# A change to a kernel

A Trainium2 kernel in raw Bass. Each change is traced through the code before it is run; then its result is given, and at the end why.

## The inputs

From the reference program:

~~~python
kernel_name = 'mk_xattn_ffn_d2_seqx_r8_4cc5ed'
~~~

The reference program's inputs, by name, type and shape:

~~~text
x: float32 [32, 128, 128]
ctx_1024: float32 [32, 128, 128]
mask_BxSxS2_ik1: int32 [32, 128, 128]
L0_xattn_Wq: float32 [128, 128]
L0_xattn_Wk: float32 [128, 128]
L0_xattn_Wv: float32 [128, 128]
L0_xattn_Wo: float32 [128, 128]
L0_ffn_W1: float32 [512, 128]
L0_ffn_b1: float32 [512]
L0_ffn_W2: float32 [128, 512]
L0_ffn_b2: float32 [128]
L1_xattn_Wq: float32 [128, 128]
L1_xattn_bq: float32 [128]
L1_xattn_Wk: float32 [32, 128]
L1_xattn_bk: float32 [32]
L1_xattn_Wv: float32 [32, 128]
L1_xattn_bv: float32 [32]
L1_xattn_Wo: float32 [128, 128]
L1_xattn_bo: float32 [128]
L1_xattn_ln_g: float32 [128]
L1_xattn_ln_b: float32 [128]
L1_ffn_wg_red: float32 [16, 128]
L1_ffn_wg: float32 [8, 16]
L1_ffn_w1: float32 [8, 128, 512]
L1_ffn_b1: float32 [8, 512]
L1_ffn_w2: float32 [8, 512, 128]
L1_ffn_b2: float32 [8, 128]
~~~

## The kernel

This version passes the check below. Parts that the changes do not touch are left out, as marked.

~~~python
from contextlib import ExitStack
from functools import partial
import numpy as np
import concourse.bass as bass
from concourse import mybir
ALU = mybir.AluOpType
ACT = mybir.ActivationFunctionType
AX = mybir.AxisListType
F32 = mybir.dt.float32
BF16 = mybir.dt.bfloat16
F16 = mybir.dt.float16
I32 = mybir.dt.int32
B, S, D = 32, 128, 128
HEADS, DK = 16, 8
# ... lines 15 to 20 left out
PAIR = 2 * S
PAIRS = B // 2
BODY = 6
AHEAD = 8
START = -4
EARLY = 8
NB = (B - AHEAD) // BODY
QSLOT = (0, 0, 1, 0, 1, 2)
KSLOT = (0, 1, 0, 2, 1, 0)
SLOTS = len(QSLOT)
FIRST_SLOTS, LAST_SLOTS = (0, 2), (1, 4, 3, 5)
ONES = float(np.uint32(0x3F803F80).view(np.float32))
STRIDE = 8
MAXROW = SLOTS
TILE = 64
# ... lines 36 to 42 stand in the diff
RW = 2 * D + 4
SCORE_AT, TOKEN_AT = 2 * D, 2 * D + 1
TOKENS = B * S
BLOCKS = B + EXPERTS - 1
# ... lines 47 to 52 left out
def build(nc, a, out):
    ctx = ExitStack()
    with ctx:
        def sb(name, shape, dt=F32):
            return ctx.enter_context(nc.sbuf_tensor(name, shape, dt))
        sems = {}
        def sem(name):
            if name not in sems:
                sems[name] = ctx.enter_context(nc.semaphore(name))
            return sems[name]
        def count(value):
            return max(value, 0) if isinstance(value, int) else value
        SCORE = ctx.enter_context(nc.psum_tensor("score", [128, 2, 512], F32))
        SCORET = ctx.enter_context(nc.psum_tensor("scoreT", [128, 2, 512], F32))
        bank = [SCORE[:, 0, :], SCORE[:, 1, :], SCORET[:, 0, :], SCORET[:, 1, :]]
        bank += [ctx.enter_context(nc.psum_tensor(f"bank{i}", [128, 512], F32)) for i in range(4, 8)]
        PVOUT = bank[4]
        MAXT = bank[7][:, 264:328].bitcast(BF16)
        XNT, VAL = bank[5][:, 0:PAIR], bank[5][:, PAIR:2 * PAIR]
        HEADED = bank[4][:, PAIR:PAIR + HEADS * HALF]
        QK = bank[6]
# ... lines 74 to 77 left out
        XR = sb("XR", [128, B, RW])
        X = XR[:, :, D:2 * D]
        LX = XR[:, :, D - EXPERTS:2 * D]
        LOGITS = XR[:, :, D - EXPERTS:D]
        eye = sb("eye", [128, 128])
        eyeb = sb("eyeb", [128, 128], BF16)
# ... lines 84 to 87 left out
        cosT = sb("cosT", [128, 128])
        sinT = sb("sinT", [128, 128])
        W0 = sb("W0", [128, 6, 128])
# ... lines 91 to 116 left out
        xmv = sb("xmv", [128, B, 2])
        xrs = sb("xrs", [128, B])
        powers = sb("powers", [128, 9])
        xn = sb("xn", [128, 2, 128])
# ... lines 121 to 123 left out
        rotA = [sb(f"rotA{i}", [128, PAIR]) for i in range(2)]
        rotB = [sb(f"rotB{i}", [128, PAIR]) for i in range(2)]
        full = [sb(f"full{i}", [128, PAIR]) for i in range(2)]
        rest = [sb(f"rest{i}", [128, PAIR]) for i in range(2)]
        pieces = [sb(f"pieces{i}", [128, 2 * 3, PAIR], BF16) for i in range(3)]
        stack = [sb(f"stack{i}", [128, HEADS // 2, 2, PAIR], BF16) for i in range(3)]
        Qs = [s[:, :, 0, :] for s in stack]
        Ks = [s[:, :, 1, :] for s in stack]
        Vc = sb("Vc", [128, BODY, HEADS * VCOL])
# ... lines 133 to 179 left out
        blank = sb("blank", [128, EXPERTS, RW])
        zero = blank[:, 0, 0:2 * D]
        nothing = blank[:, 0, 0:PAIR // 2].bitcast(BF16)
# ... lines 183 to 185 left out
        base = sb("base", [1, BLOCKS], I32)
        ends = sb("ends", [1, EXPERTS], I32)
        expert = sb("expert", [1, BLOCKS], I32)
        before = sb("before", [128, 128], F16)
        onesh = sb("onesh", [128, 128], F16)
        rows_d = nc.dram_tensor("expert_rows", [(EXPERTS + 1) * REGION, RW], F32, kind="Internal").ap()
# ... lines 192 to 200 stand in the diff
            (W1Q[:], a["W1Q"]), (W1K[:], a["W1K"]), (W1V[:], a["W1V"]),
            (W1X[:, EXPERTS:], a["W1O"]), (W1OT[:], a["W1OT"]), (cols[:, 0:5], a["cols"]),
            (rowsb[:, 0, 0:32], a["bv"].partition_broadcast(128)),
            (rowsb[:, 1, :], a["bo"].partition_broadcast(128)),
            (rowsb[:, 2, :], a["b2"].partition_broadcast(128)),
# ... lines 206 to 211 stand in the diff
            (ME[:, :, FF + FC:], a["M2b"].partition_broadcast(128)),
# ... lines 213 to 219 stand in the diff
        def p_slot(L, k, half):
            return (2 * (L * B + k % BODY) + half) % SLOTS_OF_P
        def both_pieces(b, s):
            q, k = QSLOT[s], 3 + KSLOT[s]
            return pieces[b][:, q:k + 1:k - q, :]
        body = {}
        def run(step, t):
            body["i"] = t // BODY
            step(t, t % BODY)
        def run_early(step, p):
            if isinstance(p, int) and p >= PAIRS - EARLY:
                run(step, p - (PAIRS - EARLY) - AHEAD)
        def body_loop(eng, step, first=-AHEAD, before=None, end=B + 3, nb=NB):
            for t in range(first, BODY):
                if before and t in before:
                    before[t]()
                run(step, t)
            with eng.Fori(1, nb) as i:
                body["i"] = i
                for j in range(BODY):
                    step(i * BODY + j, j)
            for t in range(nb * BODY, end):
                if before and t in before:
                    before[t]()
                run(step, t)
        def body_steps(step, first, end, before=None):
            for t in range(first, end):
                if before and t in before:
                    before[t]()
                run(step, t)
# ... lines 250 to 252 left out
        def pair_loop(eng, step):
            for p in range(2):
                step(p, p)
            with eng.Fori(1, (PAIRS - EARLY) // 2) as i:
                for b in range(2):
# ... lines 258 to 263 stand in the diff
            return not isinstance(p, int) or 0 <= p < PAIRS
        def pair(k):
# ... lines 266 to 270 left out
        def every_block(step, first, end):
            for j in range(first, end):
                step(j, j % TURNS, j // TURNS + 1)
        block = ctx.enter_context(nc.Block())
# ... lines 275 to 282 stand in the diff
            def attention(L):
                T0, P0 = L * B, L * PAIRS
                n_kv = (HEADS, KV1)[L]
                def known(value):
                    return value if isinstance(value, int) else sp.snap(value)
                def load_ctx(k):
                    p, b = pair(k), turn(k)
                    if is_pair(p):
                        read, column = known(p + P0 - 2), known(p * PAIR)
                        sp.wait_ge(sem("v_projected"), count(read))
                        sp.dma_start(ctxT[b][:], ctxd[:, bass.ds(column, PAIR)]).then_inc(sem(f"ctx_loaded{L}{b}"), 16)
# ... lines 294 to 299 left out
                def stack_free(p):
                    read = 4 * P0 if L and isinstance(p, int) and p < 3 else known(4 * (p + P0 - 2))
                    sp.wait_ge(sem("scoresT_ready"), count(read))
                def blank_max(k):
                    p, b = pair(k), turn(k)
                    if is_pair(p):
                        stack_free(p)
                        sp.dma_start(rows_of(Qs[b], MAXROW), nothing).then_inc(sem(f"stacked{L}{b}"), 16)
                def stack_first(k):
                    p, b = pair(k), turn(k)
                    if is_pair(p):
# ... lines 311 to 318 stand in the diff
                    if is_pair(p):
# ... lines 320 to 328 stand in the diff
                    if is_pair(p):
                        slots = slice(k % BODY, k % BODY + 2)
                        sp.wait_ge(sem("mask_made"), known(p + 1))
                        for lo, hi in ((0, TILE), (TILE, 0)):
                            sp.dma_start(swapped[lo:lo + TILE, slots, :], mask[hi:hi + TILE, slots, :]
                                         ).then_inc(sem(f"mask_swapped{b}"), 16)
                def max_rows(t, k):
                    if is_batch(t):
                        sp.wait_ge(sem("negmaxT_ready"), t + T0 + 1)
                        sp.dma_start(rows_of(Qs[turn(k)], MAXROW)[:, :, k % 2 * S:(k % 2 + 1) * S],
                                     negpT[k % 2][:]).then_inc(sem(f"max_rows{L}{k % 2}"), 16)
                def step(t, j):
# ... lines 341 to 350 left out
                    if L and j % 2 == 0:
# ... lines 352 to 368 stand in the diff
            sp.dma_start(rows_d[0:DUMMIES * 128, 0:2 * D].rearrange("(n p) w -> p n w", p=128),
                         zero.unsqueeze(1).broadcast_to([128, DUMMIES, 2 * D])).then_inc(sem("rows_blank"), 16)
            sp.dma_start(rows_d[0:DUMMIES * 128, 2 * D:RW], a["tails"][0:DUMMIES * 128]).then_inc(sem("rows_blank"), 16)
            sp.dma_start(blank[:, :, 2 * D:RW], a["tails"][DUMMIES * 128:].rearrange("(e p) w -> p e w", p=128)
                         ).then_inc(sem("tails_loaded"), 16)
            body_loop(sp, attention(1))
            sp.wait_ge(sem("tails_loaded"), 16)
            sp.wait_ge(sem("ends_ready"), 1)
            for e in range(EXPERTS // 2):
                row = sp.value_load(ends[0:1, e:e + 1], min_val=0, max_val=(EXPERTS + 1) * REGION - 128)
                sp.dma_start(rows_d[bass.ds(row, 128), :], blank[:, e, :]).then_inc(sem("rows_blank"), 16)
# ... lines 380 to 400 left out
        def _(pe):
            pe.wait_ge(sem("first_loaded"), FIRST_LOADED)
            def quantize_sums():
                pe.wait_ge(sem("weights_loaded"), LOADED)
                pe.wait_ge(sem("abs_summed"), 2)
                nc.tensor.matmul(SUMS, ones[:], qred[:], start=True, stop=True).then_inc(sem("abs_total"), 1)
            def attention(L, folds={}):
# ... lines 408 to 416 left out
                        pe.wait_ge(sem("xn_ready"), 2 * (p + P0) + 2)
# ... lines 418 to 431 left out
                                pe.wait_ge(sem("k_rotated"), count(2 * p))
                            else:
                                pe.wait_ge(sem("k_full"), p + P0)
# ... lines 435 to 442 left out
                        pe.wait_ge(sem("k_full"), p + P0)
# ... lines 444 to 448 left out
                def project_k(k, half):
                    p, b = pair(k), turn(k)
                    if is_pair(p) and half <= 1 - L:
                        if half == 0:
                            pe.wait_ge(sem(f"ctx_loaded{L}{b}"), 16 * turns(k))
                            if L == 0 and isinstance(p, int) and p == 0:
                                pass
                            elif L == 0:
                                pe.wait_ge(sem("q_rotated"), 2 * p + 2)
                            else:
                                pe.wait_ge(sem("q_full"), p + P0 + 1)
                                pe.wait_ge(sem("base_read"), p + 1)
                        at = SCORE[:, 0, :] if L == 0 and isinstance(p, int) and p == 0 else QK
                        mm = nc.tensor.matmul(at[:, half * PAIR:(half + 1) * PAIR], W0[:, 3, :] if half else WK, ctxT[b][:],
                                              start=True, stop=True)
                        if half == 1 - L:
                            mm.then_inc(sem("k_projected"), 1)
# ... lines 466 to 486 left out
                def masks_of_scoresT(k):
                    for c in range(2):
                        for r in range(2):
                            at = r ^ c
# ... lines 491 to 542 left out
                def pv(t, half, k):
# ... lines 544 to 550 left out
                    for r in range(2):
                        c = half * 2 + r
                        for i in range(HQ):
                            at = (packed_head(c, i) if L == 0 else c) * VCOL - r * HALF
# ... lines 555 to 584 left out
                        pe.wait_ge(sem("k_full"), pair(k + 5) + P0 + 1)
# ... lines 586 to 609 left out
                def step(t, j):
# ... lines 611 to 615 left out
                    out_transpose(t - 2)
                    if j % 2 == 0:
# ... lines 618 to 630 stand in the diff
                        project_q(j + 7, 0)
                        project_q(j + 7, 1)
# ... lines 633 to 715 left out
            def gate_turn():
                pe.wait_ge(sem("gate_unit"), 5)
                nc.tensor.transpose(FOLD[0:GATE, 0:EXPERTS], wgs[:, 1, :], eye[0:EXPERTS, 0:EXPERTS]).then_inc(sem("gate_T"), 1)
# ... lines 719 to 733 left out
                nc.tensor.matmul(FOLD, ones[:], W1G[:], start=True, stop=True).then_inc(sem("ln_summed"), 1)
            step = attention(0, {B - 8: quantize_sums, B - 6: gate_turn, B - 5: gate_through, B - 4: gate_sums,
# ... lines 736 to 741 stand in the diff
                first_transposes()
                first_up()
            body_loop(pe, step, START, {B + 1: first_products})
            rest()
            body_loop(pe, early, EARLY - AHEAD, {B + 4: counts}, LAST)
            experts()
        @block.scalar
        def _(act):
            act.wait_ge(sem("ones_set"), 1)
            nc.scalar.activation(warm[:], ones[:, 0:1], ACT.Exp).then_inc(sem("warm"), 1)
            def attention(L):
                T0, P0 = L * B, L * PAIRS
                def evac_xnT(k):
                    p = pair(k)
                    if is_pair(p):
                        act.wait_ge(sem("xn_transposed"), p + P0 + 1)
                        act.wait_ge(sem("q_projected"), count(p + P0))
                        nc.scalar.copy(xnT[:], XNT).then_inc(sem("xnT_ready"), 1)
                def whole(k, which):
                    p = pair(k)
                    if is_pair(p):
                        nm = "qk"[which]
                        act.wait_ge(sem(f"{nm}_projected"), p + P0 + 1)
                        act.wait_ge(sem(f"{nm}_pieces"), count(3 * (p + P0)))
                        nc.scalar.activation(full[which][:], QK[:, 0:PAIR], ACT.Identity, bias=cols[:, which:which + 1]
                                             ).then_inc(sem(f"{nm}_full"), 1)
                def high(k, which):
                    p = pair(k)
                    if is_pair(p):
                        nm = "qk"[which]
                        act.wait_ge(sem(f"{nm}_full"), p + P0 + 1)
                        act.wait_ge(sem(f"stacked{L}{turn(k)}"), count(16 * (SLOTS + 1) * (turns(k) - 1)))
                        nc.scalar.copy(pieces[turn(k)][:, 3 * which, :], full[which][:]).then_inc(sem(f"{nm}_high"), 1)
                def values(k):
                    p = pair(k)
                    if is_pair(p):
                        n_kv = (HEADS, KV1)[L]
                        src = VAL.rearrange("p (b n) -> p b n", b=2)[:, :, 0:n_kv * DK]
# ... lines 780 to 784 left out
                def exps(t, half, k):
                    if is_batch(t):
                        act.wait_ge(sem("scoresT_ready"), 2 * (t + T0) + half + 1)
                        act.wait_ge(sem("pv_done"), count(2 * (t + T0) + half - 2))
                        at = 2 * p_slot(L, k, half)
# ... lines 790 to 807 left out
                def normalise(k, tiles):
                    p = pair(k)
                    if is_pair(p):
                        if L == 0:
                            group = next(g for g, (_, end) in enumerate(GROUPS) if 2 * p < end) if isinstance(p, int) else len(GROUPS) - 1
                            act.wait_ge(sem("shifted0"), 2 * group + 2)
                        else:
                            act.wait_ge(sem("shifted1"), p + 1)
                        act.wait_ge(sem("xn_transposed"), count(p + P0))
                        for i in tiles:
                            x = X[:, 2 * p + i, :] if isinstance(p, int) else X[:, bass.ds(p * 2 + i, 1), :].rearrange("p o d -> p (o d)")
                            at = slice(2 * p + i, 2 * p + i + 1) if isinstance(p, int) else bass.ds(p * 2 + i, 1)
                            nc.scalar.activation(xn[:, i, :], x, ACT.Identity, bias=xsh[:, at], scale=xrs[:, at]
                                                 ).then_inc(sem("xn_ready"), 1)
                def normalise_out(k):
                    u, b = pair(k), turn(k)
                    if is_pair(u):
                        act.wait_ge(sem("m_shifted"), u + 1)
                        act.wait_ge(sem("logits_centred"), u + 1)
                        for i in range(2):
                            at = slice(2 * u + i, 2 * u + i + 1) if isinstance(u, int) else bass.ds(u * 2 + i, 1)
                            nc.scalar.activation(ex[:, b, i, :], lg[:, b, i, :], ACT.Exp, scale=mrstd[:, at]).then_inc(sem("gate_exp"), 1)
                        for i in range(2):
                            if isinstance(u, int):
                                y, x, at = XR[:, 2 * u + i, 0:D], X[:, 2 * u + i, :], slice(2 * u + i, 2 * u + i + 1)
                            else:
                                at = bass.ds(u * 2 + i, 1)
                                y = XR[:, at, 0:D].rearrange("p o d -> p (o d)")
                                x = X[:, at, :].rearrange("p o d -> p (o d)")
# ... lines 837 to 843 stand in the diff
                        if j % 2 == 0:
# ... lines 845 to 852 left out
                        evac_xnT(j + 7)
# ... lines 854 to 866 stand in the diff
                        normalise(j + 9, (0, 1))
                return step
            def ffn(early):
                def evac_xnT(p, b):
                    if is_pair(p):
                        act.wait_ge(sem("f_transposed"), p + 1)
                        act.wait_ge(sem("f_up"), count(2 * (p - 1)))
                        nc.scalar.copy(fxnT[:, b, :], bank[b][:, 0:PAIR]).then_inc(sem("f_xnT_ready"), 1)
# ... lines 875 to 885 left out
                def first_evacs():
                    act.wait_ge(sem("weights_loaded"), LOADED)
# ... lines 888 to 893 left out
            def experts():
                def step(j, r, turn):
                    n1, n2 = (r + 1) % TURNS, (r + 2) % TURNS
                    if j + 2 < BLOCKS:
                        act.wait_ge(sem("b_transposed"), count(j + 3))
                        nc.scalar.copy(bxT[n2], bank[0][:, 0:128]).then_inc(sem("b_xT_ready"), 1)
# ... lines 900 to 904 left out
                        ins.then_inc(sem("b_gelu"), 1)
# ... lines 906 to 916 stand in the diff
            rest()
            body_loop(act, early, EARLY - AHEAD, None, LAST, nb=NB - 1)
            act.wait_ge(sem("tails_loaded"), 16)
            act.wait_ge(sem("ends_ready"), 1)
            for e in range(EXPERTS // 2, EXPERTS):
                row = act.value_load(ends[0:1, e:e + 1], min_val=0, max_val=(EXPERTS + 1) * REGION - 128)
                nc.scalar.dma_start(rows_d[bass.ds(row, 128), :], blank[:, e, :]).then_inc(sem("rows_blank"), 16)
            experts()
        @block.gpsimd
        def _(pool):
            nc.gpsimd.memset(powers[:, 0:4], -0.5).then_inc(sem("powers_set"), 1)
            nc.gpsimd.memset(powers[:, 4:5], 0.5).then_inc(sem("powers_set"), 1)
            nc.gpsimd.memset(powers[:, 5:9], LN_EPS).then_inc(sem("powers_set"), 1)
# ... lines 930 to 938 stand in the diff
                nc.gpsimd.tensor_tensor(rs_, mv_[:, :, 1:2].rearrange("p n o -> p (n o)"), powers[:, 5:5 + n], ALU.add).then_inc(sem(name + "_rstd"), 1)
                pool.wait_ge(sem(name + "_rstd"), 2 * index + 1)
                nc.gpsimd.tensor_tensor(rs_, rs_, powers[:, 0:n], ALU.pow).then_inc(sem(name + "_rstd"), 1)
            def x_shift(name, tiles, n, index):
                nc.gpsimd.tensor_tensor(xsd[:, tiles], xmv[:, tiles, 1], powers[:, 5:6].broadcast_to([128, n]), ALU.add
                                        ).then_inc(sem(name + "_rstd"), 1)
                pool.wait_ge(sem(name + "_rstd"), 3 * index + 1)
                nc.gpsimd.tensor_tensor(xrs[:, tiles], xsd[:, tiles], powers[:, 0:1].broadcast_to([128, n]), ALU.pow
                                        ).then_inc(sem(name + "_rstd"), 1)
                pool.wait_ge(sem(name + "_rstd"), 3 * index + 2)
                nc.gpsimd.tensor_tensor(xsh[:, tiles], xmv[:, tiles, 0], xrs[:, tiles], ALU.mult).then_inc(sem(name + "_rstd"), 1)
                pool.wait_ge(sem(name + "_rstd"), 3 * index + 3)
                nc.gpsimd.tensor_tensor(xsh[:, tiles], zero[:, 0:n], xsh[:, tiles], ALU.subtract).then_inc(sem(name), 2)
            def x_deviation(tiles, index):
                pool.wait_ge(sem("shifted1_rstd"), 3 * index + 2)
                nc.gpsimd.tensor_tensor(xsd[:, tiles], xsd[:, tiles], xrs[:, tiles], ALU.mult).then_inc(sem("x_deviated"), 2)
            def x_group(g):
                lo, end = GROUPS[g]
                pool.wait_ge(sem("x0_stats"), 2 * end)
                x_shift("shifted0", slice(lo, end), end - lo, g)
            def attention(L):
# ... lines 960 to 962 left out
                def whole(k, which):
                    p = pair(k)
                    if is_pair(p) and not by_vector(p, which):
                        nm = "qk"[which]
                        pool.wait_ge(sem(f"{nm}_rotated"), 2 * p + 2)
                        pool.wait_ge(sem(f"{nm}_pieces"), count(3 * (p + P0)))
                        nc.gpsimd.tensor_tensor(full[which][:], rotA[which][:], rotB[which][:], ALU.add).then_inc(sem(f"{nm}_full"), 1)
                def cut(k, which):
                    p = pair(k)
                    if is_pair(p) and not by_vector(p, which):
                        nm = "qk"[which]
# ... lines 974 to 980 left out
                def split_max(t, k):
                    if is_batch(t):
                        nm = negmax[:, k % 2]
# ... lines 984 to 1002 left out
                        pool.wait_ge(sem("xn_ready"), 2 * (p + P0) + 2)
# ... lines 1004 to 1007 left out
                def mean_rstd(u):
                    if is_pair(u):
# ... lines 1010 to 1012 left out
                        nc.gpsimd.tensor_tensor(rs, mmv[:, tiles, 1], powers[:, 5:7], ALU.add).then_inc(sem("m_rstd"), 1)
# ... lines 1014 to 1017 left out
                def scatter(t):
                    if is_batch(t):
# ... lines 1020 to 1022 left out
                        nc.gpsimd.indirect_dma_start(out=rows_d, out_offset=bass.IndirectOffsetOnAxis(ap=sloti[:, t:t + 1], axis=0),
                                                     in_=XR[:, t, :], in_offset=None).then_inc(sem("scattered"), 16)
                def step(t, j):
                    split_max(t + 1, j + 1)
                    k, which = (j + 4, 1) if j % 2 == 0 else (j + 5, 0)
                    if L and j % 2 == 1:
                        out_rstd((t - 3) // 2)
                    cut(k, which)
                    if L == 0:
                        if j % 2 == 0:
# ... lines 1033 to 1039 stand in the diff
                            scatter(24)
                            scatter(25)
# ... lines 1042 to 1044 left out
                            mean_rstd((t - 5) // 2)
                        for i in scattered_at(t):
# ... lines 1047 to 1055 stand in the diff
            early = attention(1)
            def ffn_rstd(p, b):
                if is_pair(p):
                    rstd_of("f_xn_ready", p, 2, fmv[:, b], frstd[:, b], 2)
            def ffn_bias(p):
                if is_pair(p):
                    pool.wait_ge(sem("f_xn_ready"), 2 * p + 2)
                    x = X[:, 2 * p:2 * p + 2, :] if isinstance(p, int) else X[:, bass.ds(p * 2, 2), :]
                    nc.gpsimd.tensor_tensor(x, x, rowsb[:, 2:3, :].broadcast_to([128, 2, 128]), ALU.add).then_inc(sem("f_biased"), 1)
# ... lines 1065 to 1079 left out
            pool.wait_ge(sem("weights_loaded"), LOADED)
# ... lines 1081 to 1084 left out
            pool.wait_ge(sem("tokens_numbered"), 1)
            body_steps(early, EARLY - AHEAD, LAST)
            def step(j, r, turn):
                pool.wait_ge(sem("b_y_ready"), count(j + 1))
                pool.sem_inc(sem("going_out"), 1)
                at_ = by[r].bitcast(I32)[:, D:D + 1]
# ... lines 1091 to 1096 left out
        def _(dve):
            nc.vector.memset(ones[:], 1.0).then_inc(sem("ones_set"), 1)
            nc.vector.memset(XR[:, :, SCORE_AT:RW], 0.0).then_inc(sem("tails_cleared"), 1)
# ... lines 1100 to 1111 stand in the diff
                dve.wait_ge(sem(name + "_stats"), index * 2 * n + n)
                dve.sem_inc(sem("stats_seen"), 1)
                for i in range(n):
                    nc.vector.bn_aggr(mv_[:, i, :], st_[:, i, :]).then_inc(sem(name + "_stats"), 1)
            def norm_apply(name, index, n, src, mv_, rs_, dst):
                dve.wait_ge(sem(name + "_rstd"), count(2 * (index + 1)))
                for i in range(n):
                    nc.vector.tensor_scalar(dst(i), src(i), mv_[:, i, 0:1], rs_[:, i:i + 1], ALU.subtract, ALU.mult
                                            ).then_inc(sem(name), 1)
            def attention(L, folds={}):
                T0, P0 = L * B, L * PAIRS
                n_kv = (HEADS, KV1)[L]
                NORM = (2, 4)[L]
                def x_of(p):
                    if isinstance(p, int):
                        return lambda i: X[:, 2 * p + i, :]
                    return lambda i: X[:, bass.ds(p * 2 + i, 1), :].rearrange("p o d -> p (o d)")
                def rotate(k, which):
                    p = pair(k)
                    if not is_pair(p):
# ... lines 1132 to 1152 stand in the diff
                    dve.wait_ge(sem("k_pieces"), 2)
                    nc.vector.tensor_tensor(pieces[0][:, 5, :], r, pieces[0][:, 4, :], ALU.subtract).then_inc(sem("k_pieces"), 1)
                def values(k):
                    p, j = pair(k), k % BODY
                    if is_pair(p):
                        m = n_kv * DK
                        dve.wait_ge(sem("v_projected"), p + P0 + 1)
                        dve.wait_ge(sem("pv_done"), count(4 * (p + P0) - 8))
                        v = Vc[:, j:j + 2, 0:n_kv * VCOL].rearrange("p b (h e) -> p b h e", e=VCOL)[:, :, :, 0:DK]
                        bias = rowsb[:, 0, 0:m].rearrange("p (h d) -> p h d", d=DK).unsqueeze(1).broadcast_to([128, 2, n_kv, DK])
                        src = VAL.rearrange("p (b n) -> p b n", b=2)[:, :, 0:m].rearrange("p b (h d) -> p b h d", d=DK)
                        nc.vector.tensor_tensor(v, src, bias, ALU.add).then_inc(sem("v_ready"), 1)
# ... lines 1165 to 1174 left out
                def maxima(t, half, k):
                    if is_batch(t):
                        dve.wait_ge(sem("scores_ready"), 2 * (t + T0) + half + 1)
                        dve.wait_ge(sem("negmax_split"), count(4 * (t + T0) - 4))
                        nc.vector.tensor_reduce(negmax[:, k % 2, :, half * HQ:(half + 1) * HQ],
                                                SCORE[:].rearrange("p r (h k) -> p r h k", h=HQ),
                                                AX.X, ALU.max, negate=True).then_inc(sem("maxima"), 1)
# ... lines 1182 to 1212 left out
                                dve.wait_ge(sem("k_full"), pair(k + 8) + P0 + 1)
# ... lines 1214 to 1251 left out
                def carry(u):
# ... lines 1253 to 1256 left out
                    nc.vector.tensor_tensor(both[:], chosen[:, r, 0, :], chosen[:, r, 1, :], ALU.add).then_inc(sem("summed"), 1)
                    dve.wait_ge(sem("summed"), 2 * u + 1)
                    nc.vector.tensor_tensor(sums[:, (u + 1) % TURNS, :], sums[:, r, :], both[:], ALU.add).then_inc(sem("summed"), 1)
# ... lines 1260 to 1265 left out
                def place_of(u):
                    if is_pair(u):
                        dve.wait_ge(sem("ranked"), u + 1)
                        nc.vector.tensor_tensor(product[:], RANKS.rearrange("p (t e) -> p t e", e=EXPERTS), chosen[:, u % TURNS],
                                                ALU.mult).then_inc(sem("ranks_read"), 1)
                        dve.wait_ge(sem("ranks_read"), u + 1)
                        with nc.allow_low_precision("row numbers are exact"):
                            nc.vector.tensor_reduce(sloti[:, 2 * u:2 * u + 2], product[:], AX.X, ALU.add).then_inc(sem("slots_ready"), 1)
                def score(u):
                    if is_pair(u):
                        tiles = slice(2 * u, 2 * u + 2)
                        dve.wait_ge(sem("gate_exp"), 2 * u + 2)
                        nc.vector.tensor_reduce(top[:, 2, tiles], ex[:, u % TURNS], AX.X, ALU.add).then_inc(sem("gate_summed"), 1)
# ... lines 1279 to 1286 stand in the diff
                    else:
                        rotate(j + 5, 1)
# ... lines 1289 to 1291 left out
                    if isinstance(t, int) and t in folds:
# ... lines 1293 to 1321 left out
            def ffn(early):
# ... lines 1323 to 1329 left out
                def normalise(p, b):
                    if is_pair(p):
                        dve.wait_ge(sem("f_transposed"), count(p - 1))
                        norm_apply("f_xn_ready", p, 2, x_of(p), fmv[:, b], frstd[:, b], lambda i: fxn[:, b, i, :])
                def add(p):
# ... lines 1335 to 1368 left out
            def table():
# ... lines 1370 to 1396 left out
                nc.vector.scalar_tensor_tensor(place[:, 2, :], blk[:], 128.0, place[:, 1, :], ALU.mult, ALU.add).then_inc(sem("placing"), 1)
                dve.wait_ge(sem("placing"), 13)
                nc.vector.tensor_scalar(base[:], place[:, 2, :], float(EXPERTS * REGION), None, ALU.add).then_inc(sem("expert_ready"), 1)
            def experts():
# ... lines 1401 to 1404 left out
                def step(j, r, turn):
# ... lines 1406 to 1408 left out
                    if 0 <= j < BLOCKS:
# ... lines 1410 to 1414 left out
                        nc.vector.scalar_tensor_tensor(XB[r][:, 0:D], b2e[r], XB[r][:, SCORE_AT - D:SCORE_AT - D + 1],
                                                       XB[r][:, 0:D], ALU.mult, ALU.add).then_inc(sem("b_biased"), 1)
                    read_expert(j + 3)
                    if 0 <= j < BLOCKS:
                        dve.wait_ge(sem("b_biased"), count(j + 1))
                        dve.wait_ge(sem("b_down"), count(j + 1))
                        nc.vector.scalar_tensor_tensor(by[r][:, 0:D], bank[4 + r][:, 0:D], XB[r][:, SCORE_AT - D:SCORE_AT - D + 1],
                                                       XB[r][:, 0:D], ALU.mult, ALU.add).then_inc(sem("b_y_ready"), 1)
                dve.wait_ge(sem("expert_ready"), 1)
                dve.wait_ge(sem("experts_loaded"), EXPERTS_LOADED)
                read_expert(0)
# ... lines 1426 to 1432 stand in the diff
                for t in range(lo, end):
                    nc.vector.bn_aggr(xmv[:, t, :], xst[:, t, :]).then_inc(sem("x0_stats"), 1)
            step = attention(0, {B - 8: lambda: mean_abs(), B - 7: lambda: gate_unit(), B - 6: lambda: gate_turned(),
                                 B - 5: lambda: gate_plain(), B - 4: lambda: gate_centred(), B - 3: lambda: scale_norm(),
# ... lines 1437 to 1447 stand in the diff
            FW = (F1[:], F2[:].rearrange("p c n -> p (c n)"))
            def sum_weights():
                dve.wait_ge(sem("weights_loaded"), LOADED)
                for i, w in enumerate(FW):
                    nc.vector.tensor_reduce(qred[:, i:i + 1], w, AX.X, ALU.add, apply_absolute_value=True).then_inc(sem("abs_summed"), 1)
            def mean_abs():
                dve.wait_ge(sem("abs_total"), 1)
                nc.vector.tensor_scalar(qgam[:], SUMS, 1.0 / (FF * D), 1e-5, ALU.mult, ALU.add).then_inc(sem("mean_abs"), 1)
                dve.wait_ge(sem("mean_abs"), 1)
                nc.vector.reciprocal(qred[:], qgam[:]).then_inc(sem("mean_abs"), 1)
            def quantize(i):
                w = FW[i]
                dve.wait_ge(sem("mean_abs"), 2)
                nc.vector.tensor_scalar(w, w, qred[:, i:i + 1], 1.0, ALU.mult, ALU.min).then_inc(sem(f"quant{i}"), 1)
                dve.wait_ge(sem(f"quant{i}"), 1)
                nc.vector.tensor_scalar(w, w, -1.0, BIG_ROUND, ALU.max, ALU.add).then_inc(sem(f"quant{i}"), 1)
                dve.wait_ge(sem(f"quant{i}"), 2)
                nc.vector.tensor_scalar(w, w, BIG_ROUND, None, ALU.subtract).then_inc(sem("quantized"), 1)
            def gate_square():
                sum_weights()
                nc.vector.tensor_tensor(wgs[:, 0, :], wgr[:], wgr[:], ALU.mult).then_inc(sem("gate_unit"), 1)
                dve.wait_ge(sem("gate_unit"), 1)
                nc.vector.tensor_reduce(wgn[:, 0:1], wgs[:, 0, :], AX.X, ALU.add).then_inc(sem("gate_unit"), 1)
# ... lines 1471 to 1517 left out
def rope_tables():
# ... lines 1519 to 1521 left out
    cosT = np.zeros((2, DK, HEADS // 2, S), np.float32)
    sinT = np.zeros((2, DK, HEADS // 2, S), np.float32)
# ... lines 1524 to 1537 left out
def kernel(**inputs):
# ... lines 1539 to 1551 left out
    cosT, sinT = rope_tables()
# ... lines 1553 to 1589 left out
~~~

## The check

Each version is built for the chip and then run in the instruction-level simulator with its race detector on. The run must end, and the outputs must be finite and agree with the reference within bounds. A version can fail by a data race, a semaphore race, a deadlock, NaN or inf, wrong values, a read of memory that it has not written, or a refusal by the build. The simulator fills memory that was never written with NaN and refuses most reads of bytes that still belong to an earlier tile.

## Change 1, to the kernel above

~~~diff
--- before.py
+++ after.py
@@ -36,7 +36,7 @@
 VW = DK + 1
 VCOL = 32
 HALF = VCOL // 2
-GROUPS = ((0, 2), (2, 8), (8, 16), (16, 20), (20, 24), (24, 28), (28, 32))
+GROUPS = ((0, 2), (2, 8), (8, 12), (12, 16), (16, 20), (20, 24), (24, 28), (28, 32))
 SCALE = float(1.0 / np.sqrt(np.float32(DK)))
 MASKED = -float(2.0 ** 100)
 LN_EPS = 1e-5
@@ -192,9 +192,9 @@
         xd = a["x"].rearrange("b s d -> s b d")
         maskd = a["mask"].rearrange("b q k -> q b k")
         ctxd = a["ctxT"]
+        w0 = a["W0"].rearrange("n e m -> e n m")
         first_loads = [
-            (eye[:], a["eye"]), (W0[:], a["W0"].rearrange("n e m -> e n m")), (cosT[:], a["cosT"]), (sinT[:], a["sinT"]),
-            (eyeb[:], a["eyeb"]),
+            (W0[:, 0:4, :], w0[:, 0:4, :]), (eye[:], a["eye"]), (cosT[:], a["cosT"]), (sinT[:], a["sinT"]),
         ]
         other_loads = [
             (wgr[:], a["wg"]), (negI[:], a["negI"]), (upper[:], a["upper"]),
@@ -206,6 +206,7 @@
             (F1b[:], a["F1b"]), (WGR[:], a["WGR"]), (rank[:], a["rank"].partition_broadcast(128)),
             (before[:], a["before"]), (blk[:], a["blk"].rearrange("(o n) -> o n", o=1)),
         ]
+        EAGER = 13
         late_loads = [(F1[:], a["F1"]), (F2[:], a["F2"].rearrange("(c p) n -> p c n", p=128))]
         expert_loads = [
             (ME[:, :, FF:FF + FC], a["M1b"]),
@@ -213,7 +214,7 @@
             (ME[:, :, 0:FF], a["M1"].rearrange("e p n -> p e n")),
             (M2[:], a["M2"].rearrange("e (c p) n -> p e c n", p=128)),
         ]
-        X_CHUNKS = 4
+        X_CHUNKS = ((0, 2), (2, 8), (8, 16), (16, 24), (24, 32))
         FIRST_LOADED, LOADED, EXPERTS_LOADED = 16 * len(first_loads), 16 * (len(other_loads) + len(late_loads)), 16 * len(expert_loads)
         def rows_of(tile, s):
             return tile[s:s + 15 * STRIDE + 1:STRIDE]
@@ -258,6 +259,8 @@
                     step(i * 2 + b, b)
             for p in range(PAIRS - EARLY, PAIRS):
                 step(p, p % 2)
+        def first_pair(L, t):
+            return L == 0 and isinstance(t, int) and t == 1 - AHEAD
         def is_batch(t):
             return not isinstance(t, int) or 0 <= t < B
         def is_pair(p):
@@ -275,8 +278,8 @@
         @block.sync
         def _(sp):
             def load_x_chunk(c):
-                w = B // X_CHUNKS
-                sp.dma_start(X[:, c * w:(c + 1) * w, :], xd[:, c * w:(c + 1) * w, :]).then_inc(sem(f"x_loaded{c}"), 16)
+                lo, end = X_CHUNKS[c]
+                sp.dma_start(X[:, lo:end, :], xd[:, lo:end, :]).then_inc(sem(f"x_loaded{c}"), 16)
             load_x_chunk(0)
             for dst, src in first_loads:
                 sp.dma_start(dst, src).then_inc(sem("first_loaded"), 16)
@@ -311,8 +314,9 @@
                         high, middle = known(p + P0 + 1), known(3 * (p + P0) + 1)
                         sp.wait_ge(sem("q_high"), high)
                         sp.wait_ge(sem("k_high"), high)
-                        sp.wait_ge(sem("q_pieces"), middle)
                         for s in FIRST_SLOTS:
+                            if QSLOT[s] == 1:
+                                sp.wait_ge(sem("q_pieces"), middle)
                             sp.dma_start(rows_of(stack[b], s), both_pieces(b, s)).then_inc(sem(f"stacked{L}{b}"), 16)
                 def stack_last(k):
                     p, b = pair(k), turn(k)
@@ -320,9 +324,10 @@
                         middle, low = known(3 * (p + P0) + 1), known(3 * (p + P0) + 3)
                         sp.wait_ge(sem("k_pieces"), middle)
                         for s in LAST_SLOTS:
-                            if s == LAST_SLOTS[2]:
+                            if KSLOT[s] == 2:
+                                sp.wait_ge(sem("k_pieces"), low)
+                            if QSLOT[s] == 2:
                                 sp.wait_ge(sem("q_pieces"), low)
-                                sp.wait_ge(sem("k_pieces"), low)
                             sp.dma_start(rows_of(stack[b], s), both_pieces(b, s)).then_inc(sem(f"stacked{L}{b}"), 16)
                 def swap_mask(k):
                     p, b = pair(k), turn(k)
@@ -352,17 +357,25 @@
                         swap_mask(j + 4)
                 return step
             step = attention(0)
-            for t in range(-AHEAD, START):
+            run(step, -AHEAD)
+            run(step, -AHEAD + 1)
+            load_x_chunk(1)
+            sp.dma_start(eyeb[:], a["eyeb"]).then_inc(sem("rest_loaded"), 16)
+            sp.dma_start(W0[:, 4:6, :], w0[:, 4:6, :]).then_inc(sem("rest_loaded"), 16)
+            for t in range(-AHEAD + 2, START):
                 run(step, t)
-            load_x_chunk(1)
-            for dst, src in other_loads:
+            load_x_chunk(2)
+            for dst, src in other_loads[:EAGER]:
                 sp.dma_start(dst, src).then_inc(sem("weights_loaded"), 16)
+            def load_others():
+                for dst, src in other_loads[EAGER:]:
+                    sp.dma_start(dst, src).then_inc(sem("weights_loaded"), 16)
             def load_late():
                 for dst, src in late_loads:
                     sp.dma_start(dst, src).then_inc(sem("weights_loaded"), 16)
             sp.wait_ge(sem("stacks_cleared"), 6)
             sp.wait_ge(sem("zeros_set"), 1)
-            body_loop(sp, step, START, {-2: partial(load_x_chunk, 2), 1: partial(load_x_chunk, 3), 3: load_late})
+            body_loop(sp, step, START, {-2: partial(load_x_chunk, 3), -1: load_others, 1: partial(load_x_chunk, 4), 3: load_late})
             for dst, src in expert_loads:
                 sp.dma_start(dst, src).then_inc(sem("experts_loaded"), 16)
             sp.wait_ge(sem("zeros_set"), 1)
@@ -618,13 +631,17 @@
                         project_v(j + 4)
                     else:
                         xn_transposes(j + 7)
+                        if first_pair(L, t):
+                            project_k(j + 7, 0)
+                            project_k(j + 7, 1)
                     scores(t + 2, 1, j + 2)
                     scoresT(t, 1, j)
                     out_project(t - 2, j - 2)
                     regroup(t - 1)
                     if j % 2 == 0:
-                        project_k(j + 6, 0)
-                        project_k(j + 6, 1)
+                        if not first_pair(L, t - 1):
+                            project_k(j + 6, 0)
+                            project_k(j + 6, 1)
                     else:
                         if L:
                             base_logits(j + 7)
@@ -736,6 +753,8 @@
                                  B - 3: gate_of_output, B - 2: bias_through, B - 1: column_sums})
             for t in range(-AHEAD, START):
                 run(step, t)
+            pe.wait_ge(sem("rest_loaded"), 32)
+            pe.wait_ge(sem("values_cleared"), 2)
             early = attention(1)
             first_transposes, first_up, rest = ffn(early)
             def first_products():
@@ -837,7 +856,8 @@
                             nc.scalar.activation(y, x, ACT.Identity, bias=mshift[:, at], scale=mrstd[:, at]).then_inc(sem("m_normal"), 1)
                 def step(t, j):
                     if j % 2 == 0:
-                        high(j + 4, 1)
+                        if not first_pair(L, t - 3):
+                            high(j + 4, 1)
                     else:
                         high(j + 5, 0)
                     if L:
@@ -854,13 +874,16 @@
                     exps(t, 1, j)
                     if L == 0 and j % 2 == 0:
                         values(j + 4)
-                    if isinstance(t, int) and t == -AHEAD:
-                        normalise(j + 8, (0, 1))
-                    elif L == 0:
+                    if L == 0:
                         if j % 2 == 0:
-                            normalise(j + 8, (1,))
+                            if not first_pair(L, t + 1):
+                                normalise(j + 8, (1,))
                         else:
                             normalise(j + 9, (0,))
+                        if first_pair(L, t - 1):
+                            high(j + 6, 1)
+                    elif isinstance(t, int) and t == -AHEAD:
+                        normalise(j + 8, (0, 1))
                     elif j % 2 == 0:
                         normalise_out(j - 6)
                     else:
@@ -906,11 +929,10 @@
                 nc.scalar.activation(warm[:], ones[:, 0:1], ACT.Gelu).then_inc(sem("warm"), 1)
                 every_block(step, -2, BLOCKS)
             step = attention(0)
+            act.wait_ge(sem("zeros_set"), 1)
+            nc.scalar.copy(Qs[2], blank[:].rearrange("p e w -> p (e w)")[:, 0:HEADS * S // 2].bitcast(BF16).rearrange("p (h s) -> p h s", s=PAIR)).then_inc(sem("stacks_cleared"), 1)
             for t in range(-AHEAD, START):
                 run(step, t)
-                if t == -AHEAD + 2:
-                    act.wait_ge(sem("zeros_set"), 1)
-                    nc.scalar.copy(Qs[2], blank[:].rearrange("p e w -> p (e w)")[:, 0:HEADS * S // 2].bitcast(BF16).rearrange("p (h s) -> p h s", s=PAIR)).then_inc(sem("stacks_cleared"), 1)
             early = attention(1)
             first_evacs, rest = ffn(early)
             body_loop(act, step, START, {B + 1: first_evacs}, nb=NB - 1)
@@ -930,9 +952,16 @@
             nc.gpsimd.memset(blank[:], 0.0).then_inc(sem("zeros_set"), 1)
             pool.wait_ge(sem("powers_set"), 3)
             pool.wait_ge(sem("zeros_set"), 1)
-            pool.wait_ge(sem("tails_cleared"), 1)
-            nc.gpsimd.iota(XR[:].bitcast(I32)[:, :, TOKEN_AT:TOKEN_AT + 1].rearrange("p t o -> p (t o)"), pattern=[[S, B]], base=0,
-                           channel_multiplier=1).then_inc(sem("tokens_numbered"), 1)
+            def number_tokens():
+                pool.wait_ge(sem("tails_cleared"), 1)
+                nc.gpsimd.iota(XR[:].bitcast(I32)[:, :, TOKEN_AT:TOKEN_AT + 1].rearrange("p t o -> p (t o)"), pattern=[[S, B]], base=0,
+                               channel_multiplier=1).then_inc(sem("tokens_numbered"), 1)
+            def clear(i):
+                nc.gpsimd.memset(stack[i][:].bitcast(F32)[:, :, 0, :], 0.0).then_inc(sem("stacks_cleared"), 1)
+            def clear_values():
+                heads = Vc[:].rearrange("p b (h e) -> p (b h) e", e=VCOL)
+                nc.gpsimd.memset(heads[:, :, DK + 1:VCOL], 0.0).then_inc(sem("values_cleared"), 1)
+                nc.gpsimd.memset(heads[:, :, DK], 1.0).then_inc(sem("values_cleared"), 1)
             def rstd_of(name, index, n, mv_, rs_, depth=1):
                 pool.wait_ge(sem(name + "_stats"), count(2 * n * (index + 1)))
                 pool.wait_ge(sem(name), count(n * (index + 1 - depth)))
@@ -1033,7 +1062,7 @@
                             whole(j + 6, 0)
                         else:
                             whole(j + 5, 1)
-                        if isinstance(t, int) and 1 <= t <= 4:
+                        if isinstance(t, int) and 1 <= t <= 5:
                             x_group(2 + t)
                     if L:
                         if t == B:
@@ -1047,9 +1076,11 @@
                             scatter(i)
                 return step
             step = attention(0)
-            for i in range(2):
-                nc.gpsimd.memset(stack[i][:].bitcast(F32)[:, :, 0, :], 0.0).then_inc(sem("stacks_cleared"), 1)
+            clear(0)
             x_group(0)
+            clear(1)
+            clear_values()
+            number_tokens()
             x_group(1)
             for t in range(-AHEAD, START):
                 run(step, t)
@@ -1100,12 +1131,8 @@
             nc.vector.memset(onesh[:], 1.0).then_inc(sem("ones_set"), 1)
             nc.vector.memset(first[:], 0.0).then_inc(sem("ones_set"), 1)
             nc.vector.memset(negp[:], 0.0).then_inc(sem("ones_set"), 1)
-            heads = Vc[:].rearrange("p b (h e) -> p (b h) e", e=VCOL)
-            nc.vector.memset(heads[:, :, DK + 1:VCOL], 0.0).then_inc(sem("ones_set"), 1)
-            nc.vector.memset(heads[:, :, DK], 1.0).then_inc(sem("ones_set"), 1)
-            dve.wait_ge(sem("ones_set"), 6)
+            dve.wait_ge(sem("ones_set"), 4)
             nc.vector.memset(first[0:1, 2, EXPERTS:EXPERTS + 1], -128.0 * B).then_inc(sem("ones_set"), 1)
-            dve.wait_ge(sem("ones_set"), 7)
             def norm_stats(name, index, n, src, st_, mv_):
                 for i in range(n):
                     nc.vector.bn_stats(st_[:, i, :], src(i)).then_inc(sem(name + "_stats"), 1)
@@ -1132,21 +1159,25 @@
                         return
                     nm = "qk"[which]
                     dve.wait_ge(sem(f"{nm}_projected"), p + P0 + 1)
+                    if L == 0 and which == 1 and isinstance(p, int) and p == 0:
+                        cut_first_k()
+                        return
                     dve.wait_ge(sem(f"{nm}_full"), count(p + P0))
-                    first_k = L == 0 and which == 1 and isinstance(p, int) and p == 0
-                    at = SCORE[:, 0, :] if first_k else QK
+                    turn_by_tables(nm, which, QK)
+                def turn_by_tables(nm, which, at):
                     for tab, dst, off in ((cosT, rotA, 0), (sinT, rotB, PAIR)):
                         ins = nc.vector.tensor_tensor(
                             dst[which][:].rearrange("p (b s) -> p b s", b=2),
                             at[:, off:off + PAIR].rearrange("p (b s) -> p b s", b=2),
                             tab[:].unsqueeze(1).broadcast_to([128, 2, 128]), ALU.mult)
                         ins.then_inc(sem(f"{nm}_rotated"), 1)
-                    if first_k:
-                        cut_first_k()
+                def turn_first_k():
+                    dve.wait_ge(sem("k_projected"), 1)
+                    turn_by_tables("k", 1, SCORE[:, 0, :])
+                    dve.wait_ge(sem("k_rotated"), 2)
+                    nc.vector.tensor_tensor(full[1][:], rotA[1][:], rotB[1][:], ALU.add).then_inc(sem("k_full"), 1)
                 def cut_first_k():
                     h, f, r = pieces[0][:, 3, :], full[1][:], rest[1][:]
-                    dve.wait_ge(sem("k_rotated"), 2)
-                    nc.vector.tensor_tensor(f, rotA[1][:], rotB[1][:], ALU.add).then_inc(sem("k_full"), 1)
                     dve.wait_ge(sem("k_high"), 1)
                     nc.vector.tensor_tensor(pieces[0][:, 4, :], f, h, ALU.subtract).then_inc(sem("k_pieces"), 1)
                     nc.vector.tensor_tensor(r, f, h, ALU.subtract).then_inc(sem("k_pieces"), 1)
@@ -1279,8 +1310,10 @@
                         dve.wait_ge(sem("gate_summed"), u + 1)
                         nc.vector.reciprocal(XR[:, tiles, SCORE_AT], top[:, 2, tiles]).then_inc(sem("scored"), 1)
                 def step0(t, j):
-                    if isinstance(t, int) and 0 <= t <= 3:
+                    if isinstance(t, int) and 0 <= t <= 4:
                         x_group(3 + t)
+                    if first_pair(L, t):
+                        turn_first_k()
                     maxima(t + 2, 0, j + 2)
                     if j % 2 == 0:
                         rotate(j + 6, 0)
@@ -1426,7 +1459,9 @@
                 every_block(step, -2, BLOCKS)
             def x_group(g):
                 lo, end = GROUPS[g]
-                dve.wait_ge(sem(f"x_loaded{lo // (B // X_CHUNKS)}"), 16)
+                for c, (a0, a1) in enumerate(X_CHUNKS):
+                    if a0 <= lo < a1:
+                        dve.wait_ge(sem(f"x_loaded{c}"), 16)
                 for t in range(lo, end):
                     nc.vector.bn_stats(xst[:, t, :], X[:, t, :]).then_inc(sem("x0_stats"), 1)
                 dve.wait_ge(sem("x0_stats"), lo + end)
@@ -1437,11 +1472,18 @@
                                  B - 2: lambda: fold_bias(), B - 1: lambda: fold_norm()})
             def clear(i):
                 nc.vector.memset(stack[i][:].bitcast(F32)[:, :, 1, :], ONES).then_inc(sem("stacks_cleared"), 1)
+            def normalise_first():
+                dve.wait_ge(sem("shifted0_rstd"), 2)
+                for i in range(2):
+                    nc.vector.tensor_scalar(xn[:, i, :], X[:, i, :], xmv[:, i, 0:1], xrs[:, i:i + 1], ALU.subtract, ALU.mult
+                                            ).then_inc(sem("xn_ready"), 1)
+            clear(0)
             x_group(0)
+            clear(1)
+            normalise_first()
+            clear(2)
+            dve.wait_ge(sem("first_loaded"), FIRST_LOADED)
             x_group(1)
-            for i in range(3):
-                clear(i)
-            dve.wait_ge(sem("first_loaded"), FIRST_LOADED)
             for t in range(-AHEAD, START):
                 run(step, t)
             dve.wait_ge(sem("zeros_set"), 1)
~~~

### Trace

1. Hunks in order.
- GROUPS: seven to eight, (8,16) split in two.
- first_loads: W0[:,0:4], eye, cosT, sinT. eyeb and W0[:,4:6] move to `rest_loaded`.
- EAGER = 13 splits `other_loads`. X_CHUNKS becomes five ranges.
- New `first_pair`: L 0, t = -7.
- SP: chunk loading by range; `q_pieces`/`k_pieces` waits moved per slot; prologue and body loads reordered.
- PE: first project_k moved from t = -6 to t = -7; new waits on `rest_loaded` and `values_cleared`.
- ACT: first high-k moved from t = -4 to t = -6; pair 0 normalise removed for L 0; Qs[2] copy moved up.
- Pool: iota in a function, Vc memsets taken over, x_group up to t = 5.
- DVE: Vc memsets and a wait removed, first-k rotation at t = -7, `normalise_first`, x_group up to t = 4, order of clears.

2. GROUPS. DVE runs groups 0 and 1 up front and 3..7 at t = 0..4 through `x_group(3 + t)`. Pool runs 3..7 at t = 1..5 through `x_group(2 + t)`. Group 2's call is in left-out lines on both engines; it was needed before too and its index is unchanged. For group 3 (12,16), stats begin at 24, bn_stats brings 28 = lo+end, bn_aggr brings 32 = 2*end, which the pool awaits. ACT needs tile 12 at t = 3, group 3, `shifted0` >= 8, made by pool at t = 1. In the Fori, from t = 6, the wait is 2*7+2 = 16, met by pool's t = 5, the last unrolled step before the Fori. Pool's t = 5 needs pair 5 pieces and batch 6 maxima, which come from steps t <= 5 of the other engines. No cycle.

3. Chunks. Group lows 0,2,8,12,16,20,24,28 select chunks 0,1,2,2,3,3,4,4. Each group lies inside one chunk. SP issues 0, 1, 2 in the prologue, 3 at t = -2, 4 at t = 1. DVE needs chunk 3 at t = 1 and chunk 4 at t = 3. DVE now blocks on chunk 1 before its steps; SP issues it after steps -8 and -7. Could those block on DVE? `load_ctx` waits on p-2, at most 0 for pairs 0..2; stack and mask steps have pairs below 0 there. SP gets through.

4. W0 and eyeb. FIRST_LOADED is 16*4 = 64, with exactly four DMAs. project_k reads W0[:,3] and WK, whose definition is left out. project_v(j+4) reaches pair 0 at t = -4 (j = 2, k = 6, block -1: (-6+6)/2 = 0), after `pe.wait_ge(sem("rest_loaded"), 32)`. Two DMAs share that semaphore, but the wait asks for the full 32. Scores begin at t = -2 and transposes of maxima at t = -1. Covered, as far as printed.

5. other_loads. The list has 3+3+3+3 = 12 entries through b2, then F1b as the 13th, so WGR, rank, before, blk are late. All still increment `weights_loaded` and LOADED's total is unchanged. LOADED waits come after the t = 3 loads in any case. A partial wait for negI would be in left-out lines; PE, ACT and pool show none between prologue and loops. bv has 32 columns, the KV1 width, so it is for layer 1. Not decidable further.

6. SP slots. Slot 0 reads Q piece 0 and K piece 0: `q_high`, `k_high`. Slot 2 reads Q piece 1: QSLOT[2] == 1 restores the `q_pieces` wait. Last slots: 1 is (Q0,K1) under `k_pieces` middle; 4 is (Q1,K1), both waited already; 3 is (Q0,K2), waits k low; 5 is (Q2,K0), waits q low. Each piece has its wait.

7. PE first k. At t = -7, j = 5, project_k(12): block -2, (-12+12)/2 = 0. The old call at t = -6 is skipped by `first_pair(L, t - 1)`. Exactly once. It writes SCORE bank 0, untouched until scores at t = -2. DVE `turn_first_k` waits `k_projected` >= 1, then `k_rotated` >= 2, then adds. PE's path to it is xn_ready 2 and the ctx load, neither needing DVE's steps. No deadlock.

8. Does early `k_rotated` break another guard? PE's printed wait `k_rotated` >= count(2*p) before project_q overwrites QK would be 2 for pair 1, if pair 1 takes that branch; its condition is in left-out lines. Formerly that would have implied q of pair 0 was rotated (t = -6, before k at t = -5). Now 2 is reached at t = -7, before DVE reads QK for q. Suspicion: a race on bank 6. Another path: project_q of pair 1 needs xnT of pair 1. ACT at t = -5 (j = 1) first does high(6,0), pair 0, waiting `q_full` >= 1, and only then evac_xnT(8), pair 1. `q_full` comes from pool's whole after `q_rotated` >= 2. The sequencer handles ACT's waits in order, so the xnT copy, and PE behind it, follow both DVE reads. The exact xnT wait is in left-out lines, but the matmul reads xnT. The order holds.

9. project_k of pair 1 at t = -4 waits `q_rotated` >= 4, so QK is safe. SCORE bank 0's DVE reads precede `k_full`, k_high, stacking and thus scores.

10. ACT. high(j+4,1) is skipped at t = -4; high(j+6,1) at t = -6, j = 0, gives k = 6, pair 0. It waits `k_full` >= 1 from DVE t = -7. DVE's cut_first_k at t = -5 waits `k_high` >= 1, which ACT gives at t = -6. full[1] is ordered by that chain, and pair 1's write waits `k_pieces` 3.

11. normalise_first. `shifted0_rstd` >= 2 means xsd and xrs of group 0 are done; pool's own wait on x0_stats 4 orders xmv as well. Both xn tiles written, `xn_ready` 2. ACT at t = -8 skips (t+1 = -7); at t = -7 it normalises pair 1 tile 0 after `xn_transposed` >= 1, which PE raises only after xn_ready 2. Two engines increment one semaphore, but the wait at 2 can be met by DVE's increments alone. The L 1 branch keeps (0,1) at t = -8. The operands are SBUF [P,1] scalars, all starting at partition 0.

12. Clears. stacks_cleared: pool 2, DVE 3, ACT 1 = 6. ACT's copy waits `zeros_set`. Vc: columns 8 and 9..31 by pool, 0..7 by ACT or DVE, disjoint; PE waits `values_cleared` >= 2 before any pv. Iota waits `tails_cleared`; it touches a column that X loads do not.

13. ones_set: ones, onesh, first, negp = 4, then the fifth. The removed wait at 7 also covered `first`. Its readers are in left-out lines and come far later; a left-out wait of 6 or 7 would hang, but none is printed (ACT asks for 1).

14. Weighing: no printed line fails. The riskiest access is project_q of pair 1 into QK, closed by ACT's `q_full` wait ahead of evac_xnT. What remains open is unseen counts of `weights_loaded` and `ones_set`. The forecast is that it passes.

Verdict before the run: it passes the check (chance of passing: 75 in 100).

### Result

The version passed the check. It also gave the right result on a Trainium2 chip.

## Why change 1 passed

A near version deadlocked:

~~~text
DeadlockException: Deadlock detected!
simulate(): machine quiescent with 14 timeline(s) still parked — deadlock:
  Core 0: PE waits for ACT, ACT waits for PE.
  The program has branches, so an instruction said to be still to come may never run.
  Core 0: PE is stuck at I-3558 (EventSemaphore, just before kernel.py:435): xn_ready (Sem155) is 32 and must be >= 34. ACT I-8589 (Activation, kernel.py:839) would add 1, but comes 3 instructions after I-8585, where ACT is stuck; 23 more instructions would add to it.
  Core 0: ACT is stuck at I-8585 (EventSemaphore, ju
~~~

From that version to this one:

~~~diff
--- before.py
+++ after.py
@@ -883,4 +883,6 @@
                         if first_pair(L, t - 1):
                             high(j + 6, 1)
+                    elif isinstance(t, int) and t == -AHEAD:
+                        normalise(j + 8, (0, 1))
                     elif j % 2 == 0:
                         normalise_out(j - 6)
~~~

The place most easily broken is ACT's normalising of pair 0. The passing kernel did it for both layers with `if isinstance(t, int) and t == -AHEAD: normalise(j + 8, (0, 1))`. The change moves layer 0's share to DVE's `normalise_first`, which raises `xn_ready` by 2. Layer 1 has no such replacement.

At t = -8, j is 4, so `normalise(12, ...)` in block -2 is pair 0. At t = -7, k = 14 is already pair 1. Only the retained `elif` writes layer 1's pair 0. Without it, t = -8 falls into `normalise_out`, whose pair is negative there.

The near version shows this. Layer 0 leaves `xn_ready` at 16 pairs times 2, or 32. PE's `pe.wait_ge(sem("xn_ready"), 2 * (p + P0) + 2)` with p = 0 and P0 = 16 asks for 34, which matches "is 32 and must be >= 34". ACT's wait is cut off in the message. It is likely on `xn_transposed` at 17, asked both by `evac_xnT` for pair 0 and by `normalise` for pair 1, while PE has raised it 16 times.

The deciding rule comes from the code and the message: each layer's pair 0 needs its own two `xn_ready` increments before PE transposes it.

The trace in hindsight. The forecast was right. Step 11 decided it: DVE supplies layer 0's two increments and "The L 1 branch keeps (0,1) at t = -8". It did not work out that PE needs 34 there against 32, and step 14 ranked the QK overwrite as riskiest instead.



Several steps rested on left-out lines: 3 and 6 (SP call sites), 4 (WK), 5 (partial `weights_loaded` waits, the KV1 width, when the LOADED waits run), 8 (PE's xnT wait), 13 (readers of `first`). The pass shows that no left-out wait on `ones_set` or `weights_loaded` hangs in the simulator, and the race detector reported nothing. The correct chip result was a separate run.

To carry over. When a first-iteration special case in a step shared by two layers is moved to another engine for one layer, count the semaphore's increments at the other layer's first iteration against its first wait.
